# A change to a kernel

A Trainium2 kernel in raw Bass. Each change is traced through the code before it is run; then its result is given, and at the end why.

## The inputs

From the reference program:

~~~python
kernel_name = 'mk_xattn_ffn_d2_seqx_r4_553c8e'
~~~

The reference program's inputs, by name, type and shape:

~~~text
x: float32 [4, 512, 512]
ctx_2048: float32 [4, 512, 512]
mask_Bx1xS2_ff0: float32 [4, 1, 512]
L0_ffn_gate_w: float32 [64, 512]
L0_ffn_w_gate: float32 [64, 512, 352]
L0_ffn_w_up: float32 [64, 512, 352]
L0_ffn_w_down: float32 [64, 352, 512]
L0_ffn_sw_gate: float32 [512, 704]
L0_ffn_sw_up: float32 [512, 704]
L0_ffn_sw_down: float32 [704, 512]
L1_xattn_Wh: float32 [4, 128, 128]
L1_xattn_wg_w: float32 [512, 512]
L1_xattn_wo_w: float32 [512, 512]
L1_xattn_gn_gamma: float32 [512]
L1_xattn_gn_beta: float32 [512]
L1_ffn_router_w: float32 [16, 512]
L1_ffn_e_bias: float32 [16]
L1_ffn_gate_up_proj: float32 [16, 384, 512]
L1_ffn_down_proj: float32 [16, 512, 192]
L1_ffn_shared_gate_w: float32 [192, 512]
L1_ffn_shared_up_w: float32 [192, 512]
L1_ffn_shared_down_w: float32 [512, 192]
~~~

## The kernel

This version passes the check below. Parts that the changes do not touch are left out, as marked.

~~~python
import numpy as np
import concourse.bass as bass
from concourse import mybir
from contextlib import ExitStack
F32 = mybir.dt.float32
BF16 = mybir.dt.bfloat16
I32 = mybir.dt.int32
U32 = mybir.dt.uint32
ALU = mybir.AluOpType
ACT = mybir.ActivationFunctionType
AX = mybir.AxisListType
P = 128
B = 4
S = 512
D = 512
T = B * S
NT = T // P
KC = D // P
TB = S // P
# ... lines 20 to 25 left out
E0, K0, I0, CAP = 64, 6, 352, 64
E1, K1, I1 = 16, 4, 192
IS0, IS1 = 2 * I0, I1
NH, HD = 4, 128
N_TILES0 = E0 * CAP // P
N_TILES1 = T * K1 // P + E1
AHEAD = 2
SKIPPED = 1 << 20
C_ID, C_UP, C_IOTA, C_TOK, C_START = 0, 128, 256, 320, 336
C_ALL = C_START + N_TILES1
def chunks(width):
    return [(c, min(P, width - c)) for c in range(0, width, P)]
class Chain:
    def __init__(self, eng, sem):
        self.eng, self.sem, self.n = eng, sem, 0
# ... lines 41 to 44 left out
class Program:
    def __init__(self, nc, dram, ctx):
        self.nc, self.dram, self.ctx, self.sems = nc, dram, ctx, []
        self.bank = [ctx.enter_context(nc.psum_tensor(f"bank{i}", [P, 512], F32)) for i in range(8)]
        self.x = self.sb(ctx, "x_res", [P, NT, D])
        self.xnT = self.sb(ctx, "xnT", [P, KC, T])
# ... lines 51 to 58 stand in the diff
        return ctx.enter_context(self.nc.sbuf_tensor(name, shape, dt))
    def sem(self, name):
        self.sems.append(self.nc.alloc_semaphore(name=name))
        return self.sems[-1]
# ... lines 63 to 72 left out
def cross_attention(pg):
    nc, x, bank = pg.nc, pg.x, pg.bank
    with ExitStack() as ctx:
        def sb(name, shape, dt=F32):
            return pg.sb(ctx, "xa_" + name, shape, dt)
# ... lines 78 to 95 left out
        scale = sb("scale", [P, 2])
# ... lines 97 to 99 left out
        x_in = [pg.sem(f"xa_x_in{b}") for b in range(B)]
        c_in = [pg.sem(f"xa_c_in{b}") for b in range(B)]
# ... lines 102 to 111 left out
        copied = pg.sem("xa_copied")
        product = pg.sem("xa_product")
# ... lines 114 to 120 stand in the diff
            def _(sp):
                sp.dma_start(pg.const[:], pg.dram["const"]).then_inc(const_in, 16)
                for b in range(B):
                    sp.dma_start(x[:, TB * b:TB * b + TB, :],
                                 pg.dram["x"][b].rearrange("(n p) d -> p n d", p=P)).then_inc(x_in[b], 16)
                for b in range(B):
# ... lines 127 to 139 stand in the diff
                    nc.gpsimd.tensor_tensor(x[:, n, :], x[:, n, :], mask[:, n // TB, :], ALU.add).then_inc(masked, 1)
                pool.wait_ge(row_max, 1)
                nc.gpsimd.partition_all_reduce(amax[:], amp[:], P, bass.bass_isa.ReduceOp.max).then_inc(all_max, 1)
            @block.scalar
            def _(act):
                for b in range(B):
                    act.wait_ge(var_ready, b + 1)
                    nc.scalar.activation(sd[:, TB * b:TB * b + TB], var[:, TB * b:TB * b + TB],
                                         ACT.Sqrt).then_inc(sd_ready, 1)
                for n in range(NT):
                    act.wait_ge(turned, n + 1)
                    if n >= 2:
                        act.wait_ge(product, n - 1)
                    nc.scalar.copy(qxT[:, n % 2], bankb[n % 2]).then_inc(copied, 1)
            @block.vector
            def _(v):
# ... lines 156 to 160 left out
                for b in range(B):
                    tiles = range(TB * b, TB * b + TB)
                    four = slice(TB * b, TB * b + TB)
# ... lines 164 to 171 left out
                    nc.vector.tensor_copy(tmp[:, four], var[:, four]).then_inc(var_ready, 1)
                    v.wait_ge(sd_ready, b + 1)
                    rsqrt_steps(nc, link, rs[:, four], var[:, four], sd[:, four], tmp[:, four])
                    for n in tiles:
                        nc.vector.tensor_scalar(xh[:, n, :], x[:, n, :], mv[:, n, 0:1], rs[:, n:n + 1],
                                                ALU.subtract, ALU.mult).then_inc(normed, 1)
# ... lines 178 to 201 left out
                def add(n):
                    v.wait_ge(product, n + 1)
                    v.wait_ge(masked, n + 1)
                    nc.vector.scalar_tensor_tensor(out=x[:, n, :], in0=bank[2 + n % 2][:], scalar=both[:, 0:1],
                                                   in1=x[:, n, :], op0=ALU.mult, op1=ALU.add).then_inc(added, 1)
                for b in range(B):
                    four = slice(TB * b, TB * b + TB)
# ... lines 209 to 221 left out
            def _(pe):
# ... lines 223 to 231 left out
                def multiply(n):
                    pe.wait_ge(copied, n + 1)
                    if n >= 2:
                        pe.wait_ge(added, n - 1)
# ... lines 236 to 246 left out
def layernorm(pg, name, rows=None):
    nc, x, bank = pg.nc, pg.x, pg.bank
    with ExitStack() as ctx:
# ... lines 250 to 262 left out
        stored = [pg.sem(f"{name}_stored{i}") for i in range(4)]
        with nc.Block() as block:
            @block.vector
            def _(v):
# ... lines 267 to 277 left out
                for n in range(NT):
                    if n >= 4:
                        v.wait_ge(turned, n - 3)
                        if rows is not None:
                            v.wait_ge(stored[n % 4], 16 * (n // 4))
                    nc.vector.tensor_scalar(xh[:, n % 4, :], x[:, n, :], mv[:, n, 0:1], rs[:, n:n + 1],
                                            ALU.subtract, ALU.mult).then_inc(normed, 1)
            @block.scalar
            def _(act):
                act.wait_ge(var_ready, 1)
                nc.scalar.activation(sd[:], var[:], ACT.Sqrt).then_inc(sd_ready, 1)
                for n in range(NT):
                    act.wait_ge(turned, n + 1)
                    nc.scalar.copy(pg.xnT[:, :, n * P:(n + 1) * P],
                                   bank[n % 4][:].rearrange("p (k t) -> p k t", k=KC)).then_inc(copied, 1)
            @block.tensor
            def _(pe):
                for n in range(NT):
                    pe.wait_ge(normed, n + 1)
                    if n >= 4:
                        pe.wait_ge(copied, n - 3)
                    for k in range(KC):
                        last = nc.tensor.transpose(bank[n % 4][:, k * P:(k + 1) * P], xh[:, n % 4, k * P:(k + 1) * P],
                                                   pg.ident)
                    last.then_inc(turned, 1)
            if rows is not None:
                @block.sync
                def _(sp):
                    for n in range(NT):
                        sp.wait_ge(normed, n + 1)
# ... lines 308 to 314 stand in the diff
    parts = chunks(W)
    NP = len(parts)
    name = f"r{layer}_"
    groups = T // 512
    slot_list = dram[f"list{layer}"]
    n_slots = (N_TILES0 if first else N_TILES1) * P
    with ExitStack() as ctx:
        def sb(n, shape, dt=F32):
            return pg.sb(ctx, name + n, shape, dt)
        router = sb("router", [P, KC, E])
        gate_up = sb("gate_up", [P, KC, 2 * W])
        down = sb("down", [P, NP, D])
# ... lines 327 to 331 left out
        top = sb("top", [P, NT, 8])
# ... lines 333 to 335 left out
        work = sb("work", [P, 4, K, E])
        mask = sb("mask", [P, NT, E], BF16)
        before = sb("before", [P, NT + 1, E], BF16)
        pos = sb("pos", [P, NT, E])
        slot = sb("slot", [P, NT, K])
        kept = sb("kept", [P, NT, K])
        total = sb("total", [P, NT])
        ends = sb("ends", [P, 2, E])
# ... lines 344 to 352 stand in the diff
        bias_in = pg.sem(name + "bias_in")
        dve = pg.sem(name + "dve")
# ... lines 355 to 364 left out
        multiplied = pg.sem(name + "multiplied")
        downed = pg.sem(name + "downed")
# ... lines 367 to 372 stand in the diff
            def _(sp):
                sp.dma_start(router[:], dram[f"router{layer}"]).then_inc(router_in, 16)
                if not first:
                    sp.dma_start(bias[:], dram["e_bias"]).then_inc(bias_in, 16)
# ... lines 377 to 382 stand in the diff
                pe.wait_ge(router_in, 16)
                for n in range(NT):
# ... lines 385 to 390 left out
                pe.wait_ge(down_in, 16 * NP)
                def group(g):
                    for c, (o, w) in enumerate(parts):
                        if not (isinstance(g, int) and g == 0 and c < 2):
                            pe.wait_ge(multiplied, g * NP + c - 1)
                            if w < P:
                                pe.sem_inc(waited, 1)
# ... lines 398 to 405 left out
                    for j in range(TB):
                        if not (isinstance(g, int) and g == 0 and j < 2):
                            pe.wait_ge(summed, g * TB + j - 1)
# ... lines 409 to 414 left out
                for h in range(NT // per_bank if E == E0 else 1):
                    tiles = slice(h * per_bank, min(NT, (h + 1) * per_bank))
# ... lines 417 to 426 left out
            def _(act):
# ... lines 428 to 437 left out
                if first:
                    act.wait_ge(shifted, 1)
                    nc.scalar.activation(value[:], value[:], ACT.Exp)
                    nc.scalar.activation(top[:], top[:], ACT.Exp).then_inc(exp_ready, 1)
# ... lines 442 to 444 left out
            def _(v):
                link = Chain(v, dve)
                def multiply(g, c):
# ... lines 448 to 451 left out
                    nc.vector.tensor_tensor(hT[0:w, c, :], silu[0:w, c % 2, :], bank[2 * (c % 2) + 1][0:w, :],
                                            ALU.mult).then_inc(multiplied, 1)
                def add(g):
                    for j in range(TB):
                        v.wait_ge(downed, g * TB + j + 1)
                        n = g * TB + j
                        nc.vector.tensor_tensor(x[:, n, :], x[:, n, :], bank[4 + j % 2][:], ALU.add).then_inc(summed, 1)
# ... lines 459 to 503 left out
                nc.vector.tensor_copy(total[:, 0:1], total[:, 0:1] if first else at[:, 0, 0:1]).then_inc(masks_ready, 1)
# ... lines 505 to 510 left out
                else:
# ... lines 512 to 522 left out
                    link(nc.vector.tensor_tensor(
                        after[:], pg.const[:, C_START:C_START + N_TILES1].unsqueeze(2).to_broadcast([P, N_TILES1, E]),
                        ends[:, cur, :].unsqueeze(1).to_broadcast([P, N_TILES1, E]), ALU.is_ge))
                    link(nc.vector.tensor_reduce(te[:], after[:], AX.X, ALU.add))
# ... lines 527 to 529 left out
                    link(nc.vector.tensor_copy(ends[:, 1 - cur, 1:E], ends[:, cur, 0:E - 1]))
                    link(nc.vector.tensor_tensor(pos[:], bank[6][:, 0:NT * E].rearrange("p (n e) -> p n e", e=E),
# ... lines 532 to 538 stand in the diff
                    last = nc.vector.tensor_reduce(slot[:, n, :], work[:, n % 4], AX.X, ALU.add)
                link(last)
                if first:
                    link(nc.vector.tensor_scalar(kept[:], slot[:], float(CAP), None, ALU.is_lt))
                    link(nc.vector.scalar_tensor_tensor(out=slot[:], in0=at[:, :, 0:K], scalar=float(CAP), in1=slot[:],
                                                        op0=ALU.mult, op1=ALU.add))
                    link(nc.vector.tensor_tensor(slot[:], slot[:], kept[:], ALU.mult))
                    v.wait_ge(exp_ready, 1)
                    link(nc.vector.tensor_tensor(top[:, :, 0:K], top[:, :, 0:K], kept[:], ALU.mult))
                    link(nc.vector.tensor_scalar(kept[:], kept[:], float(-SKIPPED), float(SKIPPED), ALU.mult, ALU.add))
                    link(nc.vector.tensor_tensor(slot[:], slot[:], kept[:], ALU.add))
                    link(nc.vector.tensor_reduce(total[:], value[:], AX.X, ALU.add))
                else:
                    for n in range(NT):
                        link(nc.vector.tensor_tensor(work[:, n % 4], chosen[:, n],
                                                     logits[:, n, :].unsqueeze(1).to_broadcast([P, K, E]), ALU.mult))
                        last = nc.vector.tensor_reduce(top[:, n, 0:K], work[:, n % 4], AX.X, ALU.add)
# ... lines 556 to 565 stand in the diff
                        multiply(g, c)
                    add(g)
            @block.gpsimd
            def _(pool):
                pool.wait_ge(slots_ready, 1)
# ... lines 571 to 584 stand in the diff
                with pool.Fori(1, NT // 2) as q:
                    scatter(2 * q, 0, q * (16 * K))
# ... lines 587 to 620 stand in the diff
        silued = pg.sem(name + "silued")
# ... lines 622 to 624 left out
        downed = pg.sem(name + "downed")
# ... lines 626 to 631 stand in the diff
            return bank[i][:, 0:W]
        def u_ps(i):
            return bank[i][:, W:2 * W] if merged else bank[2 + i][:, 0:W]
        with nc.Block() as block:
            @block.sync
# ... lines 637 to 649 stand in the diff
                    load(2 * q, 0, True)
# ... lines 651 to 672 stand in the diff
                    pe.wait_ge(rows_in[i], (j - i) * 8 + 16)
                    pe.wait_ge(xT_ready, done(j) - 1)
                    for k in range(KC):
                        last = nc.tensor.transpose(bank[4][:, k * P:(k + 1) * P], rows[i][:, k * P:(k + 1) * P], pg.ident)
                    last.then_inc(row_turned, 1)
                def gate(j, i):
                    pe.wait_ge(gu_in[i], (j - i) * 8 + 16)
                    pe.wait_ge(xT_ready, done(j))
                    pe.wait_ge(h_ready, done(j) - 2)
# ... lines 682 to 690 left out
                    if not merged:
                        for k in range(KC):
                            for e in range(n_exp):
                                r = slice(e * M, (e + 1) * M)
                                last = nc.tensor.matmul(bank[2 + i][r, 0:W], xT[:, i, k, r],
                                                        gate_up[:, i, e, k, W:2 * W],
                                                        start=(k == 0), stop=(k == KC - 1))
                    last.then_inc(gated, 1)
                def turn_h(j, i):
                    pe.wait_ge(h_ready, done(j))
                    pe.wait_ge(hT_ready, done(j) - 1)
                    for c, (o, w) in enumerate(parts):
                        last = nc.tensor.transpose(bank[5][0:w, c * P:(c + 1) * P], h[:, i, o:o + w], pg.ident)
# ... lines 704 to 710 stand in the diff
                            r = slice(e * M, (e + 1) * M)
                            rhs = down[:, i, e, c, :] if c < full else down_rest[:, i, e, :]
# ... lines 713 to 720 left out
                for sem in (row_turned, gated, h_turned, downed):
                    pe.sem_inc(sem, AHEAD)
# ... lines 723 to 734 left out
            def _(act):
                def copy_xT(j, i):
                    act.wait_ge(row_turned, done(j))
                    act.wait_ge(gated, done(j) - 2)
                    nc.scalar.copy(xT[:, i], bank[4][:].rearrange("p (k t) -> p k t", k=KC)).then_inc(xT_ready, 1)
                def silus(j, i):
                    act.wait_ge(gated, done(j))
                    act.wait_ge(h_ready, done(j) - 2)
# ... lines 743 to 756 stand in the diff
                with act.Fori(0, n_tiles // 2 - 1) as q:
# ... lines 758 to 762 left out
                    store(2 * q + 1, 1)
# ... lines 764 to 771 stand in the diff
                    v.wait_ge(silued, j + 1)
                    v.wait_ge(h_turned, done(j) - 2)
                    nc.vector.tensor_tensor(h[:, i, :], silu[:, i, :], u_ps(i), ALU.mult).then_inc(h_ready, 1)
                def copy_hT(j):
                    v.wait_ge(h_turned, done(j))
                    v.wait_ge(downed, done(j) - 1)
                    for c, (o, w) in enumerate(parts):
                        last = nc.vector.tensor_copy(hT[0:w, c, :], bank[5][0:w, c * P:(c + 1) * P])
                    last.then_inc(hT_ready, 1)
                v.sem_inc(h_ready, AHEAD)
                v.sem_inc(hT_ready, AHEAD)
# ... lines 783 to 785 left out
                with v.Fori(1, n_tiles // 2) as q:
                    multiply(2 * q, 0)
                    copy_hT(2 * q - 1)
# ... lines 789 to 853 stand in the diff
        o = pg.sb(outer, "rt_o", [P, NT, D])
        with ExitStack() as ctx:
            retention_heads(pg, ctx, o)
        with ExitStack() as ctx:
            retention_out(pg, ctx, o)
def retention_heads(pg, ctx, o):
    nc, xnT, bank, dram = pg.nc, pg.xnT, pg.bank, pg.dram
    def sb(n, shape, dt=F32):
        return pg.sb(ctx, "rt_" + n, shape, dt)
# ... lines 863 to 879 left out
    with nc.Block() as block:
        @block.sync
        def _(sp):
            def load(h, i, again):
                if again:
                    sp.wait_ge(projected, (h - 1) * 12)
                    sp.wait_ge(weighed, (h - 1) * TB)
                sp.dma_start(wh[i][:], dram["wh"][h]).then_inc(head_in[i], 16)
                sp.dma_start(cT[i][:], dram["contextT"][h]).then_inc(head_in[i], 16)
                sp.dma_start(decay[i][:], dram["decay"][h]).then_inc(head_in[i], 16)
            load(0, 0, False)
            load(1, 1, False)
            for h in range(2, NH):
                load(h, h % 2, True)
        @block.gpsimd
        def _(pool):
            nc.gpsimd.memset(aT[:], 1.0).then_inc(ones_ready, 1)
        @block.tensor
        def _(pe):
# ... lines 899 to 933 left out
        def _(act):
            act.sem_inc(drained, 4)
            act.sem_inc(o_ready, 2)
            o_view = o[:].rearrange("p (b j) d -> p b j d", b=B)
            with act.Fori(0, NH) as h:
                for r in range(12):
                    act.wait_ge(projected, h * 12 + r + 1)
                    b = r % 4
                    dst = qT[:, b * S:(b + 1) * S] if r < 4 else kT[:, b * S:(b + 1) * S] if r < 8 else vals[:, b, :]
                    nc.scalar.copy(dst, bank[b][:]).then_inc(drained, 1)
                for t in range(TB):
                    act.wait_ge(decayed, h * TB + t + 3)
                    nc.scalar.activation(aT[:, t, t * P:S], aT[:, t, t * P:S], ACT.Abs).then_inc(made_positive, 1)
                for j in range(TB):
                    act.wait_ge(mixed, h * TB + j + 1)
                    nc.scalar.copy(o_view[:, :, j, bass.ds(h * HD, HD)],
                                   bank[6 + j % 2][:].rearrange("p (b e) -> p b e", b=B)).then_inc(o_ready, 1)
        @block.vector
        def _(v):
            v.sem_inc(decayed, 2)
            v.wait_ge(ones_ready, 1)
            def head(h, i):
                for t in range(TB):
                    v.wait_ge(scored, h * TB + t + 1)
                    cols = slice(t * P, S)
                    nc.vector.tensor_tensor(aT[:, t, cols], bank[4 + t % 2][:, cols], decay[i][:, t, cols],
                                            ALU.mult).then_inc(decayed, 1)
                    v.wait_ge(made_positive, h * TB + t + 1)
                    nc.vector.tensor_scalar(aT[:, t, cols], aT[:, t, cols], 1.0, None, ALU.max).then_inc(weighed, 1)
            with v.Fori(0, NH // 2) as q:
                head(2 * q, 0)
                head(2 * q + 1, 1)
def retention_out(pg, ctx, o):
    nc, x, xnT, bank, dram = pg.nc, pg.x, pg.xnT, pg.bank, pg.dram
    def sb(n, shape, dt=F32):
        return pg.sb(ctx, "ro_" + n, shape, dt)
# ... lines 970 to 992 left out
    added = pg.sem("ro_added")
    with nc.Block() as block:
        @block.sync
        def _(sp):
            sp.dma_start(wg[:], dram["wg"]).then_inc(wg_in, 16)
            sp.dma_start(gamma[:], dram["gamma"]).then_inc(gb_in, 16)
            sp.dma_start(beta[:], dram["beta"]).then_inc(gb_in, 16)
            sp.dma_start(wo[:], dram["wo"]).then_inc(wo_in, 16)
        @block.gpsimd
        def _(pool):
            pool.wait_ge(gb_in, 32)
            for n in range(NT):
                pool.wait_ge(centred, n + 1)
                nc.gpsimd.tensor_tensor(o[:, n, :], o[:, n, :], gamma[:], ALU.mult).then_inc(scaled, 1)
                pool.wait_ge(scaled, n + 1)
                nc.gpsimd.tensor_tensor(o[:, n, :], o[:, n, :], beta[:], ALU.add).then_inc(normed, 1)
        @block.scalar
        def _(act):
            act.wait_ge(var_ready, 1)
            nc.scalar.activation(sd[:], var[:], ACT.Sqrt).then_inc(sd_ready, 1)
            for n in range(NT):
                act.wait_ge(turned, n + 1)
                if n >= 2:
                    act.wait_ge(product, n - 1)
                nc.scalar.copy(wyT[:, n % 2], bank[2 + n % 2][:].rearrange("p (k t) -> p k t", k=KC)).then_inc(copied, 1)
        @block.vector
        def _(v):
# ... lines 1020 to 1030 left out
            for n in range(NT):
                nc.vector.tensor_scalar(o[:, n, :], o[:, n, :], mv[:, n, 0:1], rs[:, n:n + 1],
                                        ALU.subtract, ALU.mult).then_inc(centred, 1)
            def add(n):
                v.wait_ge(product, n + 1)
                nc.vector.tensor_tensor(x[:, n, :], x[:, n, :], bank[4 + n % 2][:], ALU.add).then_inc(added, 1)
            for n in range(NT):
# ... lines 1038 to 1041 left out
                nc.vector.scalar_tensor_tensor(out=wy[:, n % 2, :], in0=bank[n % 2][:], scalar=0.0, in1=o[:, n, :],
                                               op0=ALU.max, op1=ALU.mult).then_inc(wy_ready, 1)
# ... lines 1044 to 1047 left out
        def _(pe):
# ... lines 1049 to 1064 left out
            def multiply(n):
                pe.wait_ge(copied, n + 1)
                if n >= 2:
                    pe.wait_ge(added, n - 1)
# ... lines 1069 to 1080 left out
def store_x(pg, out):
    nc = pg.nc
    done = pg.sem("out_done")
    with nc.Block() as block:
        @block.sync
        def _(sp):
            for n in range(NT):
                sp.dma_start(out[n * P:(n + 1) * P, :], pg.x[:, n, :]).then_inc(done, 16)
            sp.wait_ge(done, 16 * NT)
STAGES = 4
def build(nc, dram, out):
    with ExitStack() as ctx:
        pg = Program(nc, dram, ctx)
        cross_attention(pg)
# ... lines 1095 to 1111 stand in the diff
    gamma = (1.0 - 2.0 ** (-5.0 - np.arange(NH, dtype=np.float32))).astype(np.float32)
    at = np.arange(S, dtype=np.float32)
    expo = at[None, :] - at[:, None]
    d = np.where(expo[None] <= 0, np.power(gamma[:, None, None], np.minimum(expo, 0)[None]), np.float32(0)).astype(np.float32)
    d = d / np.sqrt(d.sum(axis=-1, dtype=np.float32))[:, None, :] / np.sqrt(np.float32(HD))
    return np.ascontiguousarray(d.transpose(0, 2, 1).reshape(NH, TB, P, S).transpose(0, 2, 1, 3)).astype(np.float32)
# ... lines 1118 to 1125 left out
def rows_first(w):
    *lead, k, n = w.shape
    return np.ascontiguousarray(np.swapaxes(w.reshape(*lead, k // P, P, n), -3, -2))
def kernel(**inputs):
    import concourse.bacc as bacc
    from concourse.bass_utils import run_bass_kernel_spmd
    a = {k: np.asarray(v) for k, v in inputs.items()}
# ... lines 1133 to 1139 stand in the diff
        "context": a["ctx_2048"],
        "contextT": a["ctx_2048"].transpose(2, 0, 1).reshape(NH, HD, T),
        "mask": np.broadcast_to(a["mask_Bx1xS2_ff0"].reshape(1, B * S), (P, B * S)),
        "const": constants(),
        "router0": rows_first(a["L0_ffn_gate_w"].T),
        "router1": rows_first(a["L1_ffn_router_w"].T),
        "e_bias": np.broadcast_to(a["L1_ffn_e_bias"].reshape(1, E1), (P, E1)),
        "shared_gate_up0": rows_first(np.concatenate([a["L0_ffn_sw_gate"], a["L0_ffn_sw_up"]], axis=1)),
        "shared_down0": a["L0_ffn_sw_down"],
        "shared_gate_up1": rows_first(np.concatenate([a["L1_ffn_shared_gate_w"].T, a["L1_ffn_shared_up_w"].T], axis=1)),
        "shared_down1": a["L1_ffn_shared_down_w"].T,
        "gate_up0": gate_up0,
# ... lines 1152 to 1159 stand in the diff
        "gamma": np.broadcast_to(a["L1_xattn_gn_gamma"].reshape(1, D), (P, D)),
        "beta": np.broadcast_to(a["L1_xattn_gn_beta"].reshape(1, D), (P, D)),
# ... lines 1162 to 1164 left out
    dram, sent = {}, {}
    for name, v in arrays.items():
        v = np.ascontiguousarray(v)
        sent[f"in_{name}"] = v
# ... lines 1169 to 1176 stand in the diff
    return np.asarray(r.results[0]["out"]).reshape(B, S, D)
~~~

## The check

Each version is built for the chip and then run in the instruction-level simulator with its race detector on. The run must end, and the outputs must be finite and agree with the reference within bounds. A version can fail by a data race, a semaphore race, a deadlock, NaN or inf, wrong values, a read of memory that it has not written, or a refusal by the build. The simulator fills memory that was never written with NaN and refuses most reads of bytes that still belong to an earlier tile. The race detector takes semaphore waits and drains, with what follows from them, as order. Queue order serves between TensorE's matmuls and transposes, except in the row-tile case below; on another engine it does not order a compute instruction's write after an earlier compute instruction's read, whatever the distance. It also counts as data races, when nothing orders them, two engines on one PSUM bank and 32-partition quadrant, reads included; two matmuls from different row tiles of one tiling mode into one bank and quadrant; and two Pool instructions in which different Q7 cores both read or both write the same 16 partitions, the cores being counted from each operand's start partition. A wait on an engine's compute instruction covers its earlier compute instructions. Most reads of SBUF or PSUM bytes last written under another tensor's name are refused, padding included.

## Change 1, to the kernel above

~~~diff
--- before.py
+++ after.py
@@ -51,8 +51,6 @@
         self.const = self.sb(ctx, "const", [P, C_ALL])
         self.up = self.sb(ctx, "up", [P, P], BF16)
         self.ones = self.sb(ctx, "ones", [P, P], BF16)
-        self.slots = self.sb(ctx, "slots", [P, NT, 8], I32)
-        self.share = self.sb(ctx, "share", [P, NT, 8])
         self.tile_expert = self.sb(ctx, "tile_expert", [P, N_TILES1], I32)
         self.ident = self.const[:, C_ID:C_ID + P]
     def sb(self, ctx, name, shape, dt=F32):
@@ -114,7 +112,8 @@
         added = pg.sem("xa_added")
         listed = pg.sem("xa_listed")
         zeroed = pg.sem("xa_zeroed")
-        zeros = sb("zeros", [P, N_TILES1], I32)
+        unused = sb("unused", [P, N_TILES1, 2], I32)
+        zeros = sb("zeros", [P, D])
         bankb = [bank[i][:, :].bitcast(BF16)[:, 0:KC * P].rearrange("p (k t) -> p k t", k=KC) for i in (0, 1)]
         with nc.Block() as block:
             @block.sync
@@ -127,13 +126,19 @@
                     sp.dma_start(c[:, TB * b:TB * b + TB, :],
                                  pg.dram["context"][b].rearrange("(n p) d -> p n d", p=P)).then_inc(c_in[b], 16)
                 sp.dma_start(mask[:], pg.dram["mask"].rearrange("p (b d) -> p b d", b=B)).then_inc(mask_in, 16)
-                sp.wait_ge(zeroed, 1)
-                sp.dma_start(pg.dram["list0"].rearrange("(p t) o -> p (t o)", p=P), zeros[:, 0:N_TILES0]).then_inc(listed, 16)
-                sp.dma_start(pg.dram["list1"].rearrange("(p t) o -> p (t o)", p=P), zeros[:]).then_inc(listed, 16)
-                sp.wait_ge(listed, 32)
+                sp.wait_ge(zeroed, 3)
+                sp.dma_start(pg.dram["list0"].rearrange("(p t) o -> p (t o)", p=P),
+                             unused[:, 0:N_TILES0, :].rearrange("p t o -> p (t o)")).then_inc(listed, 16)
+                sp.dma_start(pg.dram["list1"].rearrange("(p t) o -> p (t o)", p=P),
+                             unused[:].rearrange("p t o -> p (t o)")).then_inc(listed, 16)
+                for n in range(NT):
+                    sp.dma_start(pg.dram["routed"][n * P:(n + 1) * P, :], zeros[:]).then_inc(listed, 16)
+                sp.wait_ge(listed, 32 + 16 * NT)
             @block.gpsimd
             def _(pool):
-                nc.gpsimd.memset(zeros[:], 0).then_inc(zeroed, 1)
+                nc.gpsimd.memset(unused[:, :, 0], SKIPPED).then_inc(zeroed, 1)
+                nc.gpsimd.memset(unused[:, :, 1], 0).then_inc(zeroed, 1)
+                nc.gpsimd.memset(zeros[:], 0.0).then_inc(zeroed, 1)
                 pool.wait_ge(mask_in, 16)
                 for n in range(NT):
                     pool.wait_ge(normed, n + 1)
@@ -308,7 +313,7 @@
                         sp.dma_start(rows[n * P:(n + 1) * P, :], xh[:, n % 4, :]).then_inc(stored[n % 4], 16)
                     for i in range(4):
                         sp.wait_ge(stored[i], 16 * (NT // 4))
-def route_and_share(pg, layer):
+def route_and_share(pg, layer, out=None):
     nc, x, xnT, bank, dram = pg.nc, pg.x, pg.xnT, pg.bank, pg.dram
     first = layer == 0
     E, K, W = (E0, K0, IS0) if first else (E1, K1, IS1)
@@ -344,9 +349,11 @@
         ends_i = sb("ends_i", [P, E], I32)
         te = sb("te", [P, N_TILES1]) if not first else None
         after = sb("after", [P, N_TILES1, E]) if not first else None
-        tok = sb("tok", [P, NT], I32)
-        slot_now = sb("slot_now", [P, 2, 8], I32)
-        tok_now = sb("tok_now", [P, 2, 1], I32)
+        tok = sb("tok", [P, NT, 1], I32)
+        slots = sb("slots", [P, NT, K], I32)
+        share = sb("share", [P, NT, K])
+        slot_now = sb("slot_now", [P, 2, K], I32)
+        entry_now = sb("entry_now", [P, 2, K, 2], I32)
         router_in = pg.sem(name + "router_in")
         gate_in = pg.sem(name + "gate_in")
         down_in = pg.sem(name + "down_in")
@@ -367,6 +374,7 @@
         summed = pg.sem(name + "summed")
         now_ready = pg.sem(name + "now_ready")
         waited = pg.sem(name + "waited")
+        x_stored = pg.sem(name + "x_stored")
         scattered = [pg.sem(f"{name}scattered{i}") for i in range(2)]
         with nc.Block() as block:
             @block.sync
@@ -377,6 +385,11 @@
                 sp.dma_start(gate_up[:], dram[f"shared_gate_up{layer}"]).then_inc(gate_in, 16)
                 for c, (o, w) in enumerate(parts):
                     sp.dma_start(down[0:w, c, :], dram[f"shared_down{layer}"][o:o + w, :]).then_inc(down_in, 16)
+                if out is not None:
+                    with sp.Fori(0, NT) as n:
+                        sp.wait_ge(summed, n + 1)
+                        sp.dma_start(out[bass.ds(n * P, P), :], x[:, n, :]).then_inc(x_stored, 16)
+                    sp.wait_ge(x_stored, 16 * NT)
             @block.tensor
             def _(pe):
                 per_bank = 512 // E
@@ -532,7 +545,7 @@
                                                  ends[:, 1 - cur, :].unsqueeze(1).to_broadcast([P, NT, E]), ALU.add))
                 for n in range(NT):
                     if n >= 4 and n % 4 == 0:
-                        link(nc.vector.tensor_copy(tok[:, 0:1], slot[:, 0, 0:1]))
+                        link(nc.vector.tensor_copy(tok[:, 0, :], slot[:, 0, 0:1]))
                     last = nc.vector.tensor_tensor(work[:, n % 4], chosen[:, n],
                                                    pos[:, n, :].unsqueeze(1).to_broadcast([P, K, E]), ALU.mult)
                     link(last)
@@ -556,10 +569,10 @@
                     link(last)
                     link(nc.vector.tensor_reduce(total[:], top[:, :, 0:K], AX.X, ALU.add))
                     link(nc.vector.tensor_scalar(total[:], total[:], 1e-20, None, ALU.add))
-                link(nc.vector.tensor_copy(pg.slots[:, :, 0:K], slot[:]))
+                link(nc.vector.tensor_copy(slots[:], slot[:]))
                 link(nc.vector.reciprocal(total[:], total[:]))
-                link(nc.vector.tensor_copy(tok[:], pg.const[:, C_TOK:C_TOK + NT]))
-                nc.vector.tensor_tensor(pg.share[:, :, 0:K], top[:, :, 0:K],
+                link(nc.vector.tensor_copy(tok[:, :, 0], pg.const[:, C_TOK:C_TOK + NT]))
+                nc.vector.tensor_tensor(share[:], top[:, :, 0:K],
                                         total[:].unsqueeze(2).to_broadcast([P, NT, K]), ALU.mult).then_inc(slots_ready, 1)
                 with v.Fori(1, groups) as g:
                     for c in range(NP):
@@ -571,14 +584,15 @@
                 def scatter(n, i, wait):
                     if wait is not None:
                         pool.wait_ge(scattered[i], wait)
-                    nc.gpsimd.tensor_copy(tok_now[:, i, :], tok[:, bass.ds(n, 1)])
-                    nc.gpsimd.tensor_copy(slot_now[:, i, 0:K], pg.slots[:, n, 0:K]).then_inc(now_ready, 1)
+                    nc.gpsimd.tensor_copy(entry_now[:, i, :, 0], tok[:, n, :].to_broadcast([P, K]))
+                    nc.gpsimd.tensor_copy(entry_now[:, i, :, 1].bitcast(F32), share[:, n, :])
+                    nc.gpsimd.tensor_copy(slot_now[:, i, :], slots[:, n, :]).then_inc(now_ready, 1)
                     pool.wait_ge(now_ready, n + 1)
                     pool.sem_inc(waited, 1)
                     for k in range(K):
                         nc.gpsimd.indirect_dma_start(
                             out=slot_list, out_offset=bass.IndirectOffsetOnAxis(ap=slot_now[:, i, k:k + 1], axis=0),
-                            in_=tok_now[:, i, :], in_offset=None, bounds_check=n_slots - 1,
+                            in_=entry_now[:, i, k, :], in_offset=None, bounds_check=n_slots - 1,
                             oob_is_err=False).then_inc(scattered[i], 16)
                 scatter(0, 0, None)
                 scatter(1, 1, None)
@@ -587,34 +601,42 @@
                     scatter(2 * q + 1, 1, q * (16 * K))
                 pool.wait_ge(scattered[0], 16 * K * NT // 2)
                 pool.wait_ge(scattered[1], 16 * K * NT // 2)
-def expert_tiles(pg, layer):
+def expert_tiles(pg, layer, total):
     nc, bank, dram = pg.nc, pg.bank, pg.dram
     first = layer == 0
     n_tiles, n_exp, W = (N_TILES0, 2, I0) if first else (N_TILES1, 1, I1)
     M = P // n_exp
-    parts = chunks(W)
+    parts = chunks(W) if first else [(0, W // 2), (W // 2, W // 2)]
     NP = len(parts)
-    full, rest = W // P, W % P
+    piece = parts[0][1]
+    full = W // piece
+    rest = W - full * piece
     name = f"e{layer}_"
-    slot_list, out_rows = dram[f"list{layer}"], dram[f"y{layer}"]
+    slot_list = dram[f"list{layer}"]
     with ExitStack() as ctx:
         def sb(n, shape, dt=F32):
             return pg.sb(ctx, name + n, shape, dt)
         gate_up = sb("gate_up", [P, 2, n_exp, KC, 2 * W])
-        down = sb("down", [P, 2, n_exp, full, D])
-        down_rest = sb("down_rest", [rest, 2, n_exp, D])
-        ids = [sb(f"ids{i}", [P, 1], I32) for i in range(2)]
+        down = sb("down", [piece, 2, n_exp, full, D])
+        down_rest = sb("down_rest", [rest, 2, n_exp, D]) if rest else None
+        ids = [sb(f"ids{i}", [P, 2], I32) for i in range(2)]
+        weights = [sb(f"weights{i}", [P, 2], I32) for i in range(2)]
+        targets = [sb(f"targets{i}", [M, n_exp, 2], I32) for i in range(2)]
         rows = [sb(f"rows{i}", [P, D]) for i in range(2)]
         xT = sb("xT", [P, 2, KC, P])
         silu = sb("silu", [P, 2, W])
         h = sb("h", [P, 2, W])
         hT = sb("hT", [P, NP, P])
-        y = sb("y", [P, 2, D])
+        y = [sb(f"y{i}", [P, D]) for i in range(2)]
         gu_in = [pg.sem(f"{name}gu_in{i}") for i in range(2)]
         down_in = [pg.sem(f"{name}down_in{i}") for i in range(2)]
         ids_in = [pg.sem(f"{name}ids_in{i}") for i in range(2)]
         rows_in = [pg.sem(f"{name}rows_in{i}") for i in range(2)]
-        stored = [pg.sem(f"{name}stored{i}") for i in range(2)]
+        weights_in = [pg.sem(f"{name}weights_in{i}") for i in range(2)]
+        targets_in = [pg.sem(f"{name}targets_in{i}") for i in range(2)]
+        cleared = pg.sem(name + "cleared")
+        added = [pg.sem(f"{name}added{e}") for e in range(n_exp)]
+        sums_done = pg.sem(name + "sums_done")
         row_turned = pg.sem(name + "row_turned")
         xT_ready = pg.sem(name + "xT_ready")
         gated = pg.sem(name + "gated")
@@ -626,6 +648,7 @@
         y_ready = pg.sem(name + "y_ready")
         waited = pg.sem(name + "waited")
         merged = 2 * W <= 512
+        downs = 2 if rest else 1
         def done(j):
             return j + 1 + AHEAD
         def g_ps(i):
@@ -637,13 +660,22 @@
             def _(sp):
                 def load(j, i, again):
                     if again:
+                        sp.wait_ge(rows_in[i], (j - i) * 8)
+                    rows_of = slot_list[bass.ds(j * P, P), :]
+                    sp.dma_start(ids[i][:], rows_of).then_inc(ids_in[i], 16)
+                    if again:
                         sp.wait_ge(gated, done(j) - 2)
                     e = j if first else sp.value_load(pg.tile_expert[0:1, bass.ds(j, 1)], min_val=0, max_val=E1 - 1)
                     sp.dma_start(gate_up[:, i], dram[f"gate_up{layer}"][e]).then_inc(gu_in[i], 16)
                     if again:
                         sp.wait_ge(downed, done(j) - 2)
                     sp.dma_start(down[:, i], dram[f"down{layer}"][e]).then_inc(down_in[i], 16)
-                    sp.dma_start(down_rest[:, i], dram[f"down_rest{layer}"][e]).then_inc(down_in[i], 16)
+                    if rest:
+                        sp.dma_start(down_rest[:, i], dram[f"down_rest{layer}"][e]).then_inc(down_in[i], 16)
+                    if again:
+                        sp.wait_ge(sums_done, j + 1)
+                    sp.dma_start(weights[i][:], rows_of).then_inc(weights_in[i], 16)
+                    sp.dma_start(targets[i][:], rows_of.rearrange("(e m) c -> m e c", e=n_exp)).then_inc(targets_in[i], 16)
                 load(0, 0, False)
                 load(1, 1, False)
                 with sp.Fori(1, n_tiles // 2) as q:
@@ -651,22 +683,50 @@
                     load(2 * q + 1, 1, True)
             @block.gpsimd
             def _(pool):
-                def gather(j, i, again):
-                    if again:
-                        pool.wait_ge(rows_in[i], (j - i) * 8)
-                    pool.dma_start(ids[i][:], slot_list[bass.ds(j * P, P), :]).then_inc(ids_in[i], 16)
-                    if again:
-                        pool.wait_ge(row_turned, done(j) - 2)
+                def gather(j, i):
+                    pool.wait_ge(row_turned, done(j) - 2)
                     pool.wait_ge(ids_in[i], (j - i) * 8 + 16)
                     pool.sem_inc(waited, 1)
                     nc.gpsimd.indirect_dma_start(
                         out=rows[i][:], out_offset=None, in_=dram["rows"],
-                        in_offset=bass.IndirectOffsetOnAxis(ap=ids[i][:, 0:1], axis=0)).then_inc(rows_in[i], 16)
-                gather(0, 0, False)
-                gather(1, 1, False)
-                with pool.Fori(1, n_tiles // 2) as q:
-                    gather(2 * q, 0, True)
-                    gather(2 * q + 1, 1, True)
+                        in_offset=bass.IndirectOffsetOnAxis(ap=ids[i][:, 0:1], axis=0),
+                        bounds_check=T - 1, oob_is_err=False).then_inc(rows_in[i], 16)
+                def add(j, i):
+                    if not (isinstance(j, int) and j == 0):
+                        pool.wait_ge(added[n_exp - 1], 16 * j)
+                    pool.sem_inc(sums_done, 1)
+                    pool.wait_ge(y_ready, done(j))
+                    pool.wait_ge(targets_in[i], (j - i) * 8 + 16)
+                    for e in range(n_exp):
+                        if e:
+                            pool.wait_ge(added[e - 1], 16 * j + 16)
+                        pool.sem_inc(waited, 1)
+                        nc.gpsimd.indirect_dma_start(
+                            out=total, out_offset=bass.IndirectOffsetOnAxis(ap=targets[i][:, e, 0:1], axis=0),
+                            in_=y[i][e * M:(e + 1) * M, :], in_offset=None, bounds_check=T - 1, oob_is_err=False,
+                            compute_op=ALU.add).then_inc(added[e], 16)
+                for i in range(2):
+                    nc.gpsimd.memset(rows[i][:], 0.0).then_inc(cleared, 1)
+                pool.wait_ge(cleared, 2)
+                pool.sem_inc(sums_done, 1)
+                gather(0, 0)
+                gather(1, 1)
+                gather(2, 0)
+                add(0, 0)
+                gather(3, 1)
+                add(1, 1)
+                gather(4, 0)
+                with pool.Fori(1, n_tiles // 2 - 2) as q:
+                    add(2 * q, 0)
+                    gather(2 * q + 3, 1)
+                    add(2 * q + 1, 1)
+                    gather(2 * q + 4, 0)
+                add(n_tiles - 4, 0)
+                gather(n_tiles - 1, 1)
+                for j in range(n_tiles - 3, n_tiles):
+                    add(j, j % 2)
+                for e in range(n_exp):
+                    pool.wait_ge(added[e], 16 * n_tiles)
             @block.tensor
             def _(pe):
                 def turn_rows(j, i):
@@ -704,7 +764,7 @@
                     last.then_inc(h_turned, 1)
                 def go_down(j, i):
                     pe.wait_ge(hT_ready, done(j))
-                    pe.wait_ge(down_in[i], (j - i) * 16 + 32)
+                    pe.wait_ge(down_in[i], (j - i) * 8 * downs + 16 * downs)
                     pe.wait_ge(y_ready, done(j) - 2)
                     for c, (o, w) in enumerate(parts):
                         for e in range(n_exp):
@@ -743,14 +803,12 @@
                     nc.scalar.activation(silu[:, i, :], g_ps(i), ACT.Silu).then_inc(silued, 1)
                 def store(j, i):
                     act.wait_ge(downed, done(j))
-                    act.wait_ge(stored[i], (j - i) * 8 + 16)
-                    nc.scalar.copy(y[:, i, :], bank[6 + i][:]).then_inc(y_ready, 1)
-                    act.wait_ge(y_ready, done(j))
-                    act.dma_start(out_rows[bass.ds(j * P, P), :], y[:, i, :]).then_inc(stored[i], 16)
+                    act.wait_ge(weights_in[i], (j - i) * 8 + 16)
+                    act.wait_ge(sums_done, j + 1)
+                    nc.scalar.activation(y[i][:], bank[6 + i][:], ACT.Copy,
+                                         scale=weights[i][:, 1:2].bitcast(F32)).then_inc(y_ready, 1)
                 act.sem_inc(xT_ready, AHEAD)
                 act.sem_inc(y_ready, AHEAD)
-                for i in range(2):
-                    act.sem_inc(stored[i], 16)
                 copy_xT(0, 0)
                 silus(0, 0)
                 copy_xT(1, 1)
@@ -764,8 +822,6 @@
                 silus(n_tiles - 1, 1)
                 store(n_tiles - 2, 0)
                 store(n_tiles - 1, 1)
-                for i in range(2):
-                    act.wait_ge(stored[i], n_tiles // 2 * 16 + 16)
             @block.vector
             def _(v):
                 def multiply(j, i):
@@ -789,65 +845,23 @@
                     multiply(2 * q + 1, 1)
                     copy_hT(2 * q)
                 copy_hT(n_tiles - 1)
-def combine(pg, layer, out=None):
-    nc, x, dram = pg.nc, pg.x, pg.dram
-    K = K0 if layer == 0 else K1
-    n_slots = (N_TILES0 if layer == 0 else N_TILES1) * P
-    name = f"c{layer}_"
+def add_routed(pg):
+    nc, x = pg.nc, pg.x
     with ExitStack() as ctx:
-        y = [[pg.sb(ctx, f"{name}y{i}_{k}", [P, D]) for k in range(K)] for i in range(2)]
-        slot_now = pg.sb(ctx, name + "slot_now", [P, 2, 8], I32)
-        cleared = pg.sem(name + "cleared")
-        now_ready = pg.sem(name + "now_ready")
-        waited = pg.sem(name + "waited")
-        fetched = [[pg.sem(f"{name}fetched{i}_{k}") for k in range(K)] for i in range(2)]
-        summed = pg.sem(name + "summed")
-        out_done = pg.sem(name + "out_done")
+        y = pg.sb(ctx, "routed_rows", [P, NT, D])
+        fetched = [pg.sem(f"routed_fetched{b}") for b in range(B)]
         with nc.Block() as block:
-            @block.gpsimd
-            def _(pool):
-                for i in range(2):
-                    for k in range(K):
-                        last = nc.gpsimd.memset(y[i][k][:], 0.0)
-                last.then_inc(cleared, 1)
-                pool.wait_ge(cleared, 1)
-                def fetch(n, i, again):
-                    if again:
-                        pool.wait_ge(fetched[i][K - 1], (n - i) * 8)
-                    nc.gpsimd.tensor_copy(slot_now[:, i, 0:K], pg.slots[:, n, 0:K]).then_inc(now_ready, 1)
-                    pool.wait_ge(now_ready, n + 1)
-                    if again:
-                        pool.wait_ge(summed, (n - 1) * K)
-                    pool.sem_inc(waited, 1)
-                    for k in range(K):
-                        nc.gpsimd.indirect_dma_start(
-                            out=y[i][k][:], out_offset=None, in_=dram[f"y{layer}"],
-                            in_offset=bass.IndirectOffsetOnAxis(ap=slot_now[:, i, k:k + 1], axis=0),
-                            bounds_check=n_slots - 1, oob_is_err=False).then_inc(fetched[i][k], 16)
-                fetch(0, 0, False)
-                fetch(1, 1, False)
-                with pool.Fori(1, NT // 2) as q:
-                    fetch(2 * q, 0, True)
-                    fetch(2 * q + 1, 1, True)
+            @block.sync
+            def _(sp):
+                for b in range(B):
+                    sp.dma_start(y[:, TB * b:TB * b + TB, :], pg.dram["routed"][b * S:(b + 1) * S, :].rearrange(
+                        "(n p) d -> p n d", p=P)).then_inc(fetched[b], 16)
             @block.vector
             def _(v):
-                with v.Fori(0, NT // 2) as q:
-                    n = 2 * q
-                    for i in range(2):
-                        for k in range(K):
-                            v.wait_ge(fetched[i][k], n * 8 + 16)
-                            if k:
-                                v.wait_ge(summed, (n + i) * K + k)
-                            nc.vector.scalar_tensor_tensor(out=x[:, n + i, :], in0=y[i][k][:],
-                                                           scalar=pg.share[:, n + i, k:k + 1], in1=x[:, n + i, :],
-                                                           op0=ALU.mult, op1=ALU.add).then_inc(summed, 1)
-            if out is not None:
-                @block.sync
-                def _(sp):
-                    with sp.Fori(0, NT) as n:
-                        sp.wait_ge(summed, n * K + K)
-                        sp.dma_start(out[bass.ds(n * P, P), :], x[:, n, :]).then_inc(out_done, 16)
-                    sp.wait_ge(out_done, 16 * NT)
+                for b in range(B):
+                    four = slice(TB * b, TB * b + TB)
+                    v.wait_ge(fetched[b], 16)
+                    nc.vector.tensor_tensor(x[:, four, :], x[:, four, :], y[:, four, :], ALU.add)
 def retention(pg):
     nc, x, xnT, bank, dram = pg.nc, pg.x, pg.xnT, pg.bank, pg.dram
     with ExitStack() as outer:
@@ -1095,17 +1109,16 @@
         if STAGES > 1:
             layernorm(pg, "ln0", rows=dram["rows"])
             route_and_share(pg, 0)
-            expert_tiles(pg, 0)
-            combine(pg, 0)
+            expert_tiles(pg, 0, dram["routed"])
+            add_routed(pg)
             pg.clear_semaphores()
         if STAGES > 2:
             layernorm(pg, "ln1")
             retention(pg)
         if STAGES > 3:
             layernorm(pg, "ln2", rows=dram["rows"])
-            route_and_share(pg, 1)
-            expert_tiles(pg, 1)
-            combine(pg, 1, out)
+            route_and_share(pg, 1, out)
+            expert_tiles(pg, 1, out)
         else:
             store_x(pg, out)
 def decay_table():
@@ -1133,7 +1146,7 @@
     gate_up0 = rows_first(np.concatenate([a["L0_ffn_w_gate"], a["L0_ffn_w_up"]], axis=2))
     gate_up0 = gate_up0.reshape(E0 // 2, 2, P, KC, 2 * I0).transpose(0, 2, 1, 3, 4)
     down0 = a["L0_ffn_w_down"]
-    full0, full1 = I0 // P * P, I1 // P * P
+    full0 = I0 // P * P
     down1 = a["L1_ffn_down_proj"].transpose(0, 2, 1)
     arrays = {
         "x": a["x"],
@@ -1152,8 +1165,7 @@
         "down0": down0[:, :full0].reshape(E0 // 2, 2, full0 // P, P, D).transpose(0, 3, 1, 2, 4),
         "down_rest0": down0[:, full0:].reshape(E0 // 2, 2, I0 - full0, D).transpose(0, 2, 1, 3),
         "gate_up1": rows_first(a["L1_ffn_gate_up_proj"].transpose(0, 2, 1)).reshape(E1, P, 1, KC, 2 * I1),
-        "down1": down1[:, :full1].reshape(E1, P, 1, 1, D),
-        "down_rest1": down1[:, full1:].reshape(E1, I1 - full1, 1, D),
+        "down1": down1.reshape(E1, 2, I1 // 2, D).transpose(0, 2, 1, 3).reshape(E1, I1 // 2, 1, 2, D),
         "wh": a["L1_xattn_Wh"],
         "wg": rows_first(a["L1_xattn_wg_w"]),
         "wo": rows_first(a["L1_xattn_wo_w"]),
@@ -1169,8 +1181,8 @@
         dram[name] = nc.dram_tensor(f"in_{name}", v.shape, mybir.dt.from_np(v.dtype), kind="ExternalInput").ap()
     dram["rows"] = nc.dram_tensor("rows", (T, D), F32).ap()
     for layer, tiles in ((0, N_TILES0), (1, N_TILES1)):
-        dram[f"list{layer}"] = nc.dram_tensor(f"list{layer}", (tiles * P, 1), I32).ap()
-        dram[f"y{layer}"] = nc.dram_tensor(f"y{layer}", (tiles * P, D), F32).ap()
+        dram[f"list{layer}"] = nc.dram_tensor(f"list{layer}", (tiles * P, 2), I32).ap()
+    dram["routed"] = nc.dram_tensor("routed", (T, D), F32).ap()
     out = nc.dram_tensor("out", (T, D), F32, kind="ExternalOutput").ap()
     build(nc, dram, out)
     r = run_bass_kernel_spmd(nc, [sent], core_ids=[0])
~~~

### Trace

1. Hunks in order.
- `Program`: drops `pg.slots` and `pg.share`.
- `cross_attention`: `unused` [128, 80, 2] I32 and `zeros` [128, 512] F32; three Pool memsets on `zeroed`; SP fills `list0`, `list1` and `routed`; `listed` goes to 32 + 16·16.
- `route_and_share`: new `out`; local `slots`, `share`, `entry_now`; `tok` gains an axis; SP stores `x` to `out` on `summed` and `x_stored`; `scatter` writes (token, weight) pairs.
- `expert_tiles`: new `total`; layer 1 parts become 96 + 96; tiles `weights`, `targets`, `y[i]`; semaphores `weights_in`, `targets_in`, `cleared`, `added`, `sums_done`; `stored` removed.
- `load` on SP now fetches `ids`, `weights` and `targets`. Pool gets `add`, an accumulating scatter, and a new issue order. `go_down` waits with `downs`. `store` scales by the weight.
- `combine` is replaced by `add_routed`; `build`, `down1` and the DRAM tensors follow.

2. Initialisation. N_TILES0 = 64·64/128 = 32 and N_TILES1 = 2048·4/128 + 16 = 80. The memsets of `unused[:, :, 0]` and `unused[:, :, 1]` write alternate 4-byte words and both start at partition 0, so each Q7 core keeps its own 16 partitions. `sp.wait_ge(zeroed, 3)` needs all three increments. `list0` (4096, 2) as `p (t o)` is [128, 64], matching `unused[:, 0:32, :]`. Eighteen DMAs give 288 = 32 + 16·16, the value waited for.

3. `scatter`. Are `tok`, `slots` and `share` written before Pool reads them? The DVE writes `slots`, `tok`, then `share` with `.then_inc(slots_ready, 1)`; Pool waits on `slots_ready`, which covers the earlier DVE instructions. The three copies end in `now_ready`, waited at n + 1 before the DMAs read `entry_now`. The rewrite of slot i at q = 1 waits for `scattered[i]` ≥ 16K, the full count of the K DMAs issued so far on it; q = 7 waits for 7·16K. All operands of the three copies are in SBUF, which Pool may access.

4. Store of `x` in layer 1. `add(g)` increments `summed` once per tile n = 4g + j. The printed PE wait `summed ≥ g*TB + j - 1` is 1 at g = 0, j = 2, meaning tile 0 is added, so the count starts at 0. SP's `summed ≥ n + 1` then covers tile n. `x_stored ≥ 256` closes the block before any accumulate into `out`.

5. Meaning of `sums_done`. It is a new name and every use stands in the diff. Pool alone increments it: once after `cleared ≥ 2` (value 1), and once in each `add(j)`, after `added[n_exp - 1] ≥ 16*j`. After the increment in `add(j)` the value is j + 2. A wait for j + 1 is therefore met by `add(j - 1)`, when the scatters of tile j − 2 have landed. This protects `y[i]`, `targets[i]` and, through `y_ready`, `weights[i]`. As data order it is sound; whether it can be reached is the next question.

6. The two queues run by hand for layer 0, with done(j) = j + 3.
- SP `load(0)` and `load(1)` have no waits: `ids_in[0]` = 16, `ids_in[1]` = 16.
- Pool: memsets, `cleared ≥ 2`, `sums_done` = 1.
- `gather(0, 0)`: `row_turned ≥ 1`, met by PE's `sem_inc(sem, AHEAD)`; `ids_in[0] ≥ 16`; `rows_in[0]` = 16.
- `gather(1, 1)`: `row_turned ≥ 2`, `ids_in[1] ≥ 16`; `rows_in[1]` = 16.
- SP `load(2, 0, True)`: `rows_in[0] ≥ 16` is met, so `ids_in[0]` = 32. Next come `gated ≥ 3` and `downed ≥ 3` (tile 0), and last `sp.wait_ge(sums_done, j + 1)`, which is ≥ 3.
- `gather(2, 0)`: `row_turned ≥ 3`, `ids_in[0] ≥ 32`; it runs.
- `add(0, 0)`: `sums_done` = 2, then `y_ready ≥ 3` and `targets_in[0] ≥ 16`. `store(0)` needs `sums_done ≥ 1` and `weights_in[0] ≥ 16`, both met.
- `gather(3, 1)`: `pool.wait_ge(ids_in[i], (j - i) * 8 + 16)` is `ids_in[1] ≥ 32`.

7. Who raises `ids_in[1]` to 32? Only `sp.dma_start(ids[i][:], rows_of).then_inc(ids_in[i], 16)` inside `load(3, 1, True)`, since the diff removed Pool's own `ids` DMA. SP reaches `load(3)` only after the end of `load(2)`, which holds at `sums_done ≥ 3`. The value 3 comes from `pool.sem_inc(sums_done, 1)` in `add(1, 1)`. Pool's program reads `add(0, 0)`, `gather(3, 1)`, `add(1, 1)`, so that increment stands behind `gather(3, 1)`. The Trainium skill, "DMA: Bandwidth & Descriptors", states that a semaphore wait for a DMA happens on the issuing sequencer before dispatch, so neither queue steps past its wait. The cycle is: Pool waits for `ids_in[1]` = 32 while it holds 16, and SP waits for `sums_done` = 3 while it holds 2. The order of the PE calls is left out; it can only add waits, as PE increments neither semaphore. The cycle holds on every schedule.

8. Can a fault come earlier inside `expert_tiles`?
- `rows[i]`: memset, then `cleared ≥ 2` before the first gather. Rows skipped by `bounds_check=T - 1` (id 2^20) stay 0 and carry the right name.
- `ids[0]` is rewritten in `load(2)` only after `rows_in[0] ≥ 16`, when the gather that read it is complete.
- `add(0)`: the same skill page warns that an accumulating DMA needs unique indices and must wait for another access to the same bytes. Each half of 64 rows belongs to one expert, and e = 1 waits for `added[0] ≥ 16`. `routed` was zeroed in step 2.
- `go_down`: layer 0 has piece 128, full 2, rest 96, so `downs` = 2 and the wait is (j − i)·16 + 32, with two DMAs per load: 32 at j = 0, 64 at j = 2.
- `store`: ScalarE reads `bank[6 + i]` after `downed`, with a [128, 1] fp32 scale in SBUF at byte 4 of the row, which is element-aligned.
None of these fires before the cycle.

9. Removed waits. `stored[i]` guarded `y`, and `sums_done` takes that over. The `fetched` and `summed` waits of `combine` leave with their tiles. `add_routed` waits on one `fetched[b]` per DMA at 16.

10. Later trips and layer 1. The pattern repeats: `gather(2q + 3)` needs `load(2q + 2)` finished, that is `sums_done ≥ 2q + 3` from `add(2q + 1)`, again issued after it. With 80 tiles layer 1 has the same cycle at j = 3. There piece = 96, full = 2, rest = 0 and `downs` = 1, and `down` [96, 2, 1, 2, 512] matches `down1` (16, 96, 1, 2, 512). The matmul lines of `go_down` are left out.

11. Space. Layer 0 `expert_tiles` holds `gate_up` 45,056 B, `down` 16,384 B and `down_rest` 8,192 B beside the 64 KiB of `x` and `xnT`. `routed_rows` is 32 KiB in its own scope. Both totals are far from the limit.

12. Weighing. Steps 2 to 4, 8, 9 and 11 close without a race, an unwritten read or an illegal operand on the printed lines. A build refusal of the strided `bitcast` or of the accumulating indirect DMA is possible, but nothing printed shows one. The cycle of step 7 is certain and is met in the first `expert_tiles` call. The run is expected to stop with Pool in `gather(3, 1)` and SP at the end of `load(2, 0, True)`: a deadlock.

Verdict before the run: it deadlocks (chance of passing: 2 in 100).

### Result

The version deadlocked.

~~~text
DeadlockException: Deadlock detected!
simulate(): machine quiescent with 5 timeline(s) still parked — deadlock:
  Core 0: PL waits for SP, SP waits for PL.
  The program has branches, so an instruction said to be still to come may never run.
  Core 0: PL is stuck at I-1868 (EventSemaphore, just before kernel.py:690): e0_ids_in1 (Sem162) is 16 and must be >= 32. SP I-1805 (DMACopy, kernel.py:665) would add 16, but comes 3 instructions after I-1796, where SP is stuck.
  Core 0: SP is stuck at I-1796 (DMACopy, kernel.py:677): e0_sums_done (Sem172) is 2 and must be >= 3. PL I-1873 (EventSemaphore, just before kernel.py:704) would add 1, but comes 3 instructions after I-1868, where PL is stuck; 6 more instructions would add to it.
  Core 0: PE is stuck at I-2158 (EventSemaphore, just before kernel.py:736): e0_rows_in1 (Sem164) is 16 and must be >= 32. PL I-1871 (DMACopy, kernel.py:690) would add 16, but comes 2 instructions after I-1868, where PL is stuck; 2 more instructions would add to it.
  Core 0: ACT is stuck at I-2271 (EventSemaphore, just before kernel.py:799): e0_row_turned (Sem173) is 5 and must be >= 6. PE I-2115 (Matmult, kernel.py:736) adds 1 on each pass of its loop, and PE is stuck in that loop at I-2158; 1 more instruction would add to it.
  Core 0: DVE is stuck at I-2325 (EventSemaphore, just before kernel.py:830): e0_silued (Sem176) is 3 and must be >= 4. ACT I-2247 (Activation, kernel.py:803) adds 1 on each pass of its loop, and ACT is stuck in that loop at I-2271; 2 more instructions would add to it.
~~~

## Trying a fix

Step 7 found it: PL at `e0_ids_in1` 16 of 32, SP at `e0_sums_done` 2 of 3. `store(1)` follows `copy_xT(3)` on ACT, so `add(1, 1)` cannot precede `gather(3, 1)`. The repair frees SP: Pool fetches `weights` and `targets` after its own `added` wait.

~~~diff
--- before.py
+++ after.py
@@ -673,8 +673,4 @@
                     if rest:
                         sp.dma_start(down_rest[:, i], dram[f"down_rest{layer}"][e]).then_inc(down_in[i], 16)
-                    if again:
-                        sp.wait_ge(sums_done, j + 1)
-                    sp.dma_start(weights[i][:], rows_of).then_inc(weights_in[i], 16)
-                    sp.dma_start(targets[i][:], rows_of.rearrange("(e m) c -> m e c", e=n_exp)).then_inc(targets_in[i], 16)
                 load(0, 0, False)
                 load(1, 1, False)
@@ -692,8 +688,14 @@
                         in_offset=bass.IndirectOffsetOnAxis(ap=ids[i][:, 0:1], axis=0),
                         bounds_check=T - 1, oob_is_err=False).then_inc(rows_in[i], 16)
+                def fetch(j, i):
+                    rows_of = slot_list[bass.ds(j * P, P), :]
+                    pool.dma_start(weights[i][:], rows_of).then_inc(weights_in[i], 16)
+                    pool.dma_start(targets[i][:], rows_of.rearrange("(e m) c -> m e c", e=n_exp)).then_inc(targets_in[i], 16)
                 def add(j, i):
                     if not (isinstance(j, int) and j == 0):
                         pool.wait_ge(added[n_exp - 1], 16 * j)
                     pool.sem_inc(sums_done, 1)
+                    if not (isinstance(j, int) and j in (0, n_tiles - 1)):
+                        fetch(j + 1, 1 - i)
                     pool.wait_ge(y_ready, done(j))
                     pool.wait_ge(targets_in[i], (j - i) * 8 + 16)
@@ -710,4 +712,6 @@
                 pool.wait_ge(cleared, 2)
                 pool.sem_inc(sums_done, 1)
+                fetch(0, 0)
+                fetch(1, 1)
                 gather(0, 0)
                 gather(1, 1)
~~~

SP no longer waits for `sums_done`, so `load(3)` can fetch its ids before `add(1, 1)`. In `add(j)` the tiles of j − 1 are free: `added` has reached 16·j and `add(j - 1)` waited for `y_ready`. Counts stay 16 per tile and slot, and no tile grows. The risks are the left-out PE order, a second fault in the accumulating scatter that the deadlock hid, and the Pool-issued `targets` pattern; none looks likely. Chance of passing: 83 in 100.

The patched version passed the check.

The run confirms that the cycle is gone in both layers and that the accumulating scatter and the Pool-issued `targets` pattern pass; the patched version was not run on a chip. The patch cures the fault: `sums_done` still guards `store`. The try's statement that `store(1)` follows `copy_xT(3)` rests on left-out lines of the ACT loop; the messages bear it out, since ACT is parked inside that loop at `e0_row_turned` 6, the value that `copy_xT(3)` waits for, and `store(2 * q + 1, 1)` ends the loop's body. It gives up issuing the `weights` and `targets` loads on SP. Pool could instead take back its own `ids` DMA, as before the change; no run tested that.

## Why change 1 failed

Two in-order queues must not each hold, behind the wait at which it stands, the increment that the other's wait needs. The program order of `load` and of Pool's calls decides this. Before the change Pool loaded `ids` itself, and `load` had no `sums_done` wait.

A chip would hang too (not run): the Trainium skill, "DMA: Bandwidth & Descriptors", says a DMA's semaphore wait is made on the issuing sequencer before dispatch.

The trace in hindsight. Step 7 decided it, on the values of step 6. One detail of step 8 is too wide: skipped rows stay 0 only in the first gather into each `rows[i]`, and from `gather(2, 0)` on a skipped row keeps what an earlier tile left there. This does not bear on the deadlock. The results settle the doubt of step 12: the build accepted the strided `bitcast` and the accumulating indirect DMA, and the patched version passed with both. Steps 4, 6 and 10 leaned on left-out lines: the start value of `summed`, the order of PE's calls and the `go_down` matmuls. The layer 1 cycle of step 10 was not reached, since layer 0 stopped first; the patched version removes it, as both layers share the code.

To carry over. When a change moves an instruction to another engine's queue, or adds a wait to a queue, write out the queues involved in issue order for the first trips. Check that the increment each wait needs is not issued behind an instruction that depends, directly or through other queues, on a later instruction of the waiting queue.
